# A change to a kernel

A Trainium2 kernel in raw Bass. Each change is traced through the code before it is run; then its result is given, and at the end why.

## The inputs

From the reference program:

~~~python
kernel_name = 'mk_perceiver_d1_seqx_r2_0f4abe'
~~~

The reference program's inputs, by name, type and shape:

~~~text
x: float32 [16, 64, 512]
ctx_1024: float32 [16, 512, 512]
L0_xattn_Wq: float32 [512, 512]
L0_xattn_bq: float32 [512]
L0_xattn_Wk: float32 [512, 512]
L0_xattn_bk: float32 [512]
L0_xattn_Wv: float32 [512, 512]
L0_xattn_bv: float32 [512]
L0_attn_x_proj_w: float32 [1024, 512]
L0_attn_dt_proj_w: float32 [1024, 512]
L0_attn_dt_proj_b: float32 [1024]
L0_attn_A_log: float32 [1024, 16]
L0_attn_D: float32 [1024]
L0_attn_B_proj_w: float32 [16, 512]
L0_attn_C_proj_w: float32 [16, 512]
L0_attn_conv_w: float32 [1024, 1, 4]
L0_attn_conv_b: float32 [1024]
L0_attn_out_proj_w: float32 [512, 1024]
L0_ffn_gate_weight: float32 [16, 512]
L0_ffn_e_bias: float32 [16]
L0_ffn_gate_proj: float32 [16, 256, 512]
L0_ffn_up_proj: float32 [16, 256, 512]
L0_ffn_down_proj: float32 [16, 512, 256]
~~~

## The kernel

This version passes the check below. Parts that the changes do not touch are left out, as marked.

~~~python
from contextlib import ExitStack
import concourse.bass as bass
from concourse import mybir
ALU = mybir.AluOpType
ACT = mybir.ActivationFunctionType
F32 = mybir.dt.float32
I32 = mybir.dt.int32
U32 = mybir.dt.uint32
AX_X = mybir.AxisListType.X
P = 128
D = 512
DC = D // P
T = 64
NB = 16
S_CTX = 512
KEYS = S_CTX // 2
KC = KEYS // P
G = 4
GB = NB // G
GT = GB * T
NT = GT // P
NU = 2 * GB
TI = T // 2
H = 8
DH = D // H
Q = H * TI
QB = Q // P
DI = 1024
NBK = DI // P
NS = 16
SW = NBK * GT
TAPS = 4
E = 16
TOPK = 4
I = 256
IC = I // P
NG = 4
GBS = (4, 4, 4, 4)
NGR = len(GBS)
GTS = [n * T for n in GBS]
NTS = [n // P for n in GTS]
NUS = [2 * n for n in GBS]
TILE0 = [sum(NTS[:g]) for g in range(NGR)]
UNIT0 = [sum(NUS[:g]) for g in range(NGR)]
NTILES = sum(NTS)
WAVES = ((0, 1, 2), (3,))
WAVE_OF = [w for g in range(NGR) for w in range(len(WAVES)) if g in WAVES[w]]
WTILES = [[TILE0[g] + t for g in gs for t in range(NTS[g])] for gs in WAVES]
CAP = [P * len(t) for t in WTILES]
BLOCKS = [(TOPK * c + E * (P - 1)) // P for c in CAP]
BLOCK0 = [sum(BLOCKS[:w]) for w in range(len(WAVES))]
ROWS = [E * c + b * P - TOPK * c for c, b in zip(CAP, BLOCKS)]
CLEAR_ROWS = 512
CLEARS = [(w, r, min(r + CLEAR_ROWS, ROWS[w])) for w in range(len(WAVES)) for r in range(0, ROWS[w], CLEAR_ROWS)]
CLEAR_UNITS = range(8, 16)
JMAX = max(CAP) // P
NW = 3
NX = 3
REST = 10
OUT_STEP = BLOCKS[0] - REST
EPS = 1e-5
RESET = 1e30
C_BQ = 0
C_BV = C_BQ + DC
C_DTB = C_BV + DC
C_CW = C_DTB + NBK
C_CB = C_CW + NBK * TAPS
C_D = C_CB + NBK
C_A = C_D + NBK
C_BK = C_A + NBK * NS
C_EB = C_BK + DC * H
C_T4 = C_EB + E
C_T16 = C_T4 + NG * NG
C_ID = C_T16 + E * E
C_END = C_ID + P
LEAD, TAIL, PRE = 4, 2, 2
LN_AFTER = 3
SCAN_PARTS = 4
SUMMED = range(NGR - 1)
NDEC = 3
STATS_UNIT = 3
def unit_states(g, k):
    n = NS - LEAD - TAIL - 2
    return list(range(LEAD + k * n // NUS[g + 1], LEAD + (k + 1) * n // NUS[g + 1]))
def scan_parts(q):
    n0 = 2 * SCAN_PARTS
    return [(n // SCAN_PARTS, n % SCAN_PARTS) for n in range(n0, NS * SCAN_PARTS)
            if (n - n0) * (BLOCKS[0] + 1 - REST) // (NS * SCAN_PARTS - n0) - 1 == q]
def a_jobs():
    out = [("norm", 0)] * NTS[0]
    for g in range(NGR):
# ... lines 92 to 108 left out
A_JOBS = a_jobs()
CTX_DONE = [len(A_JOBS) - A_JOBS[::-1].index(("wctx", n)) for n in range(2 * NB)]
PROBS_JOB = [A_JOBS.index(("probs", n)) + 1 for n in range(2 * NB)]
CONV_JOBS = [A_JOBS.index(("xp", g)) for g in range(NGR)]
def perceiver_block(nc, x, ctx_t, ctx_n, wq_t, wk_w, wv_t, xp_t, dt_t, bc_t, ow_t, gate_t,
                    eg_t, eu_t, ed_t, params, bc_dram, out):
    with ExitStack() as es:
        def sb(name, cols, dtype=F32, stack=es):
            return stack.enter_context(nc.sbuf_tensor(name, [P, cols], dtype))
        def sem(name):
            return es.enter_context(nc.semaphore(name))
# ... lines 120 to 123 left out
        bcT = [nrm_[0:2 * NS, 0:GTS[g]] for g in range(NGR)]
        fx_ = sb("ffn_x", NT * D)
        fx = fx_[:, :].rearrange("p (n d) -> p n d", d=D)
        xT_ = sb("normed_t", DC * GT)
        xT = [xT_[:, 0:DC * GTS[g]].rearrange("p (c t) -> p c t", c=DC) for g in range(NGR)]
# ... lines 129 to 150 left out
        cnt = sb("expert_tokens", E)
        iota = sb("iota_f32", 1 + JMAX + E * len(WAVES))
        iota_i = sb("iota", 1 + JMAX + E * len(WAVES), I32)
        IO_B, IO_J, IO_C = 0, 1, 1 + JMAX
        tab_ = sb("block_table", 4 * E + 4 + TOPK * NTILES)
        tabs = [sb(f"block_entry_{w}", 2, I32) for w in range(len(WAVES))]
        st_ = sb("stats", 6 * NTILES)
        mv_ = sb("mean_var", 2 * NT)
# ... lines 159 to 167 left out
        with ExitStack() as early:
# ... lines 169 to 177 left out
            XP = 2 * GB * (T + TAPS - 1)
# ... lines 179 to 186 left out
            QT_ = sb("queries_ctx", NU * DC * Q, stack=early)
            QT = [QT_[:, 0:NUS[g] * DC * Q].rearrange("p (u c q) -> p u c q", u=NUS[g], c=DC) for g in range(NGR)]
# ... lines 189 to 194 left out
        dlt, u = ([a.rearrange("p (k t) -> p k t", k=NBK) for a in v] for v in (del_s, u_s))
        wb_ = [sb(f"expert_w_{s}", 2 * DC * I + IC * D)[:, :] for s in range(NW)]
        w_gu = [v[:, 0:2 * DC * I].rearrange("p (g c i) -> p g c i", g=2, c=DC) for v in wb_]
        w_dn = [v[:, 2 * DC * I:].rearrange("p (c d) -> p c d", c=IC) for v in wb_]
# ... lines 199 to 203 left out
        sb("unused", DC * 2 * NS)
        xb = [sb(f"block_x_{s}", D)[:, :] for s in range(NX)]
        yb = [sb(f"block_y_{s}", D)[:, :] for s in range(NX)]
        pick_ = sb("route_pick", TOPK * 6 * E)
        sb("unused_2", 2 * SW - NX * 2 * D - TOPK * 6 * E)
        acc_last = sb("y_acc", SW)
        acc_s = [(dA[(NS * (g + 1) - 1) % NDEC] if g in SUMMED else acc_last)[:, 0:NBK * GTS[g]] for g in range(NGR)]
        acc = [v.rearrange("p (k t) -> p k t", k=NBK) for v in acc_s]
        def route_buffers(c):
            n = NT * E * E
            if c < NGR - 2:
                return hs_[:, 0:n], hs_[:, n:2 * n], hs_[:, 2 * n:2 * n + 2 * TOPK * NT * E]
            return route_[:, 0:n], route_[:, n:2 * n], pick_[:, :]
        def ffn_xT(c):
            v = pp_ if c < NGR - 2 else route_
            return v[:, 1024:1024 + DC * GTS[c]].rearrange("p (c t) -> p c t", c=DC)
        kb_dram = nc.dram_tensor("key_bias_rows", (NGR, QB, H // QB * TI, NU), F32, kind="Internal").ap()
        xd = [nc.dram_tensor(f"dispatched_{w}", (ROWS[w], D), F32, kind="Internal").ap() for w in range(len(WAVES))]
        yd = [nc.dram_tensor(f"expert_out_{w}", (BLOCKS[w] * P, D), F32, kind="Internal").ap() for w in range(len(WAVES))]
        bank = [es.enter_context(nc.psum_tensor(f"bank{i}", [P, 512], F32)) for i in range(8)]
        X = (bank[0], bank[1])
# ... lines 225 to 263 left out
        s_full = sem("scores_full")
# ... lines 265 to 279 left out
        acc_rdy = sem("y_acc_copied")
        zero_rdy = sem("zero_rows_ready")
        cleared = sem("dispatch_rows_cleared")
        cst_rdy = sem("index_constants_ready")
        fx_rdy = sem("ffn_x_ready")
# ... lines 285 to 300 left out
        QPAIRS = DC * DC // 4
        D_LAST = sum(NTS) + sum(NTS[:NGR - 1])
        D_OUT = [sum(NTS[:g + 2]) + sum(NTS[:g + 1]) for g in range(NGR)]
        class Count:
            n = 0
        def in_phase(c):
            return c < NGR - 2
        block = es.enter_context(nc.Block())
        @block.sync
        def _(sp):
            def load_ctx_t(n):
                if n < 2 * NB:
                    if n >= 2:
                        sp.wait_ge(s_full, n - 1)
                    sp.dma_start(ctxT[n % 2], ctx_t[n // 2, n % 2].rearrange("(c p) k -> p c k", p=P))\
                      .then_inc(ctxT_in[n % 2], 16)
            def load_ctx_n(n):
                if n < 2 * NB:
                    if n >= 2:
                        sp.wait_ge(a_full, CTX_DONE[n - 2])
                    rows = ctx_n[n // 2].rearrange("(j p two) d -> two p j d", p=P, two=2)
                    sp.dma_start(ctxN[n % 2], rows[n % 2]).then_inc(ctxN_in[n % 2], 16)
            def load_proj(g):
                sp.wait_ge(x1_rdy, g + 1)
                sp.dma_start(dtw, dt_t.rearrange("(c p) n -> p c n", p=P)).then_inc(dtw_in, 16)
                sp.dma_start(xp, xp_t.rearrange("(c p) n -> p c n", p=P)).then_inc(xpw_in, 16)
            def bc_of(g):
                n = 2 * NS * P
                v = bc_dram.rearrange("g s t -> (g s t)")[TILE0[g] * n:(TILE0[g] + NTS[g]) * n]
                return v.rearrange("(s t) -> s t", t=GTS[g])
            def store_bc(g):
                sp.wait_ge(bc_rdy, g + 1)
                sp.dma_start(bc_of(g), bcT[g]).then_inc(bc_out, 16)
                sp.wait_ge(bc_out, 16 * (g + 1))
            def load_bc(k):
                if k >= 2:
                    sp.wait_ge(step_done, k - 1)
                g = k // NS
                src = bc_of(g).rearrange("(w s) t -> s w t", w=2)[k % NS]
                sp.dma_start(bcs[k % 2][:, 0:2 * GTS[g]].rearrange("p (w t) -> p w t", w=2),
                             src.unsqueeze(0).to_broadcast([P, 2, GTS[g]])).then_inc(bc_in[k % 2], 16)
            def spread_key_bias(g):
                sp.wait_ge(kb_rdy, g + 1)
                rows = kb_dram[g].rearrange("b r u -> b (r u)")[:, 0:H // QB * GTS[g]]
                sp.dma_start(rows.rearrange("b (h t) -> (b h) t", h=H // QB), kb[g]).then_inc(kb_out, 16)
                sp.wait_ge(kb_out, 16 * (g + 1))
                if g >= 2:
                    sp.wait_ge(nm_rdy, UNIT0[g - 1])
                sp.dma_start(rowb_[:, g % 2 * NU * QB:g % 2 * NU * QB + NUS[g] * QB].rearrange("p (b u) -> p b u", b=QB),
                             rows.rearrange("b (p u) -> p b u", p=P)).then_inc(rowb_in, 16)
            def expert_of(w, j):
                sp.wait_ge(tab_rdy, w + 1)
                return sp.value_load(tabs[w][j:j + 1, 0:1], min_val=0, max_val=E - 1)
            def load_gate_up(w, j):
                q = BLOCK0[w] + j
                e = expert_of(w, j)
                if q >= NW:
                    sp.wait_ge(gu_full, q - NW + 1)
                for p, t in enumerate((eg_t, eu_t)):
                    sp.dma_start(wb_[q % NW][:, p * DC * I:(p + 1) * DC * I],
                                 t[bass.DynSlice(e, 1)].rearrange("o (p c) i -> p (o c i)", p=P)).then_inc(gu_in[q % NW], 16)
            def load_down(w, j):
                q = BLOCK0[w] + j
                e = expert_of(w, j)
                if q >= NW:
                    sp.wait_ge(y_full, q - NW + 1)
                sp.dma_start(wb_[q % NW][:, 2 * DC * I:],
                             ed_t[bass.DynSlice(e, 1)].rearrange("o (p c) d -> p (o c d)", p=P)).then_inc(dn_in[q % NW], 16)
            def load_block_x(w, j):
                q = BLOCK0[w] + j
                sp.wait_ge(tab_rdy, w + 1)
                row = sp.value_load(tabs[w][j:j + 1, 1:2], min_val=0, max_val=ROWS[w] - P)
                if j == 0:
                    sp.wait_ge(dispatched, 16 * TOPK * sum(len(WTILES[v]) for v in range(w + 1)))
                if q >= NX:
                    sp.wait_ge(xt_full, q - NX + 1)
                sp.dma_start(xb[q % NX], xd[w][bass.DynSlice(row, P)]).then_inc(xb_in[q % NX], 16)
            def store_block_y(w, j):
                q = BLOCK0[w] + j
                sp.wait_ge(y_rdy, q + 1)
                sp.dma_start(yd[w][j * P:(j + 1) * P], yb[q % NX]).then_inc(yb_out[q % NX], 16)
            def store_out(n, t):
                sp.wait_ge(comb_done, n + 1)
                sp.dma_start(out[t * P:(t + 1) * P], xs[:, t, :]).then_inc(out_done, 16)
# ... lines 385 to 391 left out
            load_ctx_n(0)
            sp.dma_start(wv, wv_t.rearrange("(c p) e -> p c e", p=P)).then_inc(wv_in, 16)
            sp.dma_start(xs[:, NTS[0]:, :], x_v[:, NTS[0]:, :]).then_inc(xr_in, 16)
            sp.dma_start(bcw, bc_t.rearrange("(c p) e -> p c e", p=P)).then_inc(sw_in, 16)
            sp.dma_start(gwt, gate_t.rearrange("(c p) e -> p c e", p=P)).then_inc(sw_in, 16)
            sp.dma_start(ow, ow_t.rearrange("(k p) d -> p k d", p=P)).then_inc(ow_in, 16)
            spread_key_bias(0)
            for n in range(1, NUS[0] + 1):
                load_ctx_t(n + 1)
                load_ctx_n(n)
            load_proj(0)
            store_bc(0)
            load_bc(0)
            load_bc(1)
            for g in range(NGR - 1):
                for s in range(LEAD):
                    load_bc(g * NS + s + 2)
                    if s == 1:
                        spread_key_bias(g + 1)
                for k in range(NUS[g + 1]):
                    n = UNIT0[g + 1] + k + 1
                    load_ctx_t(n + 1)
                    load_ctx_n(n)
                    for s in unit_states(g, k):
                        load_bc(g * NS + s + 2)
                for s in range(NS - TAIL, NS):
                    load_bc(g * NS + s)
                load_proj(g + 1)
                store_bc(g + 1)
                load_bc((g + 1) * NS)
                load_bc((g + 1) * NS + 1)
            sp.wait_ge(ys_rdy, NGR)
            load_bc((NGR - 1) * NS + 2)
            for w in range(len(WAVES)):
                n = BLOCKS[w]
                if w == 0:
                    for j in range(NW):
                        load_gate_up(w, j)
                        load_down(w, j)
                    for j in range(NX):
                        load_block_x(w, j)
                    load_bc((NGR - 1) * NS + 3)
                for j in range(-2, n + 1):
                    if 0 <= j + 2 < n - NX:
                        load_block_x(w, j + 2 + NX)
                    if 0 <= j + 1 < n - NW:
                        load_gate_up(w, j + 1 + NW)
                    elif 0 <= j + 1 < n and w == 0:
                        load_gate_up(1, j + 1 + NW - n)
                    if 0 <= j - 1 < n - NW:
                        load_down(w, j - 1 + NW)
                    elif 0 <= j - 1 and w == 0:
                        load_down(1, j - 1 + NW - n)
                    if 0 <= j - 1:
                        store_block_y(w, j - 1)
                    if w == 0 and j == n - 2:
                        for i in range(NX):
                            load_block_x(1, i)
                    if w == 0:
                        for state, part in scan_parts(j - 1):
                            if part == SCAN_PARTS - 1 and state + 2 < NS:
                                load_bc((NGR - 1) * NS + state + 2)
                    elif j % 2 == 0 and (j - 6) // 2 in range(len(WTILES[0])):
                        store_out((j - 6) // 2, WTILES[0][(j - 6) // 2])
            for i, t in enumerate(WTILES[1]):
                store_out(len(WTILES[0]) + i, t)
            sp.wait_ge(out_done, 16 * NTILES)
        @block.tensor
        def _(pe):
            ja, jd, norms = Count(), Count(), Count()
            ha = {}
            def job_a():
                if ja.n >= 2:
                    pe.wait_ge(a_free, ja.n - 1)
                ja.n += 1
                return bank[6 + (ja.n - 1) % 2]
            def job_d():
                if jd.n >= 2:
                    pe.wait_ge(d_free, jd.n - 1)
                jd.n += 1
                return bank[(0 if jd.n <= D_LAST else 4) + (jd.n - 1) % 2]
            def transposes(src, n):
                per = 512 // (n * P)
                for c0 in range(0, DC, per):
                    b = job_a()
                    for c in range(per):
                        for t in range(n):
                            mm = pe.transpose(b[:, (c * n + t) * P:(c * n + t + 1) * P],
                                              src[:, t, (c0 + c) * P:(c0 + c + 1) * P], ident)
                    mm.then_inc(a_full, 1)
            def norm_transposes(first, n):
                norms.n += 1
                pe.wait_ge(nrm_rdy, norms.n)
                transposes(nrm[:, first:first + n, :], n)
            def ffn_logits(c):
                n = NTS[c]
                fxT = ffn_xT(c)
                pe.wait_ge(fx_rdy, c + 1)
                transposes(fx[:, 0:n, :], n)
                b = job_a()
                pe.wait_ge(fxt_rdy, c + 1)
                for t in range(n):
                    for k in range(DC):
                        mm = pe.matmul(b[:, t * E:(t + 1) * E], fxT[:, k, t * P:(t + 1) * P], gwt[:, k, :],
                                       start=(k == 0), stop=(k == DC - 1))
                mm.then_inc(a_full, 1)
            def positions(c):
# ... lines 499 to 504 left out
                for t in range(NTS[c]):
                    o = b[:, t * E:(t + 1) * E]
                    before = [v for v in WTILES[w] if v < TILE0[c] + t]
                    for v in before:
                        pe.matmul(o, ones8[:, :].to_broadcast([P, P]), at(v), start=(v == before[0]), stop=False)
                    mm = pe.matmul(o, tri_[:, :], at(TILE0[c] + t), start=not before, stop=True)
                mm.then_inc(a_full, 1)
                if c == WAVES[w][-1]:
                    b = job_a()
                    for v in WTILES[w]:
                        mm = pe.matmul(b[:, 0:E], ones8[:, :].to_broadcast([P, P]), at(v), start=(v == WTILES[w][0]), stop=(v == WTILES[w][-1]))
                    mm.then_inc(a_full, 1)
            def attn_prep(g):
# ... lines 518 to 540 left out
                for c in range(DC):
                    for mp in range(2):
                        if mp == 0:
                            pe.wait_ge(q_free, g * QPAIRS + c)
                            pair = X
                        else:
                            pair = job_a(), job_a()
                        for k in range(2):
# ... lines 549 to 561 left out
            def start_sum(g):
                pe.wait_ge(ys_rdy, g + 1)
                for c in range(NBK * GTS[g] // 512):
                    pe.matmul(y_bank[c][:, :], ident, th_tmp[g][:, c * 512:(c + 1) * 512], start=True, stop=False)
            def sum_state(g, j):
                pe.wait_ge(step_done, g * NS + j + 1)
                for c in range(NBK * GTS[g] // 512):
                    mm = pe.matmul(y_bank[c][:, :], ident, dA[(g * NS + j) % NDEC][:, c * 512:(c + 1) * 512],
                                   start=False, stop=(j == NS - 1))
                mm.then_inc(state_summed, 1)
            def scores(g, k):
                n = UNIT0[g] + k
                pe.wait_ge(ctxT_in[n % 2], 16 * (n // 2 + 1))
                if n >= 2:
                    pe.wait_ge(p_exp, n - 1)
                for qb in range(QB):
                    o = bank[n % 2][:, qb * KEYS:(qb + 1) * KEYS]
                    for c in range(DC):
                        mm = pe.matmul(o, QT[g][:, k, c, qb * P:(qb + 1) * P], ctxT[n % 2][:, c, :],
                                       start=(c == 0), stop=(c == DC - 1))
                mm.then_inc(s_full, 1)
            def probs_t(n):
                pe.wait_ge(p_nrm, n + 1)
                b = job_a()
                for j in range(KC):
                    for qb in range(QB):
                        mm = pe.transpose(b[:, j * Q + qb * P:j * Q + (qb + 1) * P],
                                          prob[n % 2][:, qb, j * P:(j + 1) * P], ident)
                mm.then_inc(a_full, 1)
            def weighted_ctx(n):
                pe.wait_ge(a_free, PROBS_JOB[n])
                pe.wait_ge(ctxN_in[n % 2], 16 * (n // 2 + 1))
                for half in range(2):
                    b = job_a()
                    for cc in range(2):
                        c = 2 * half + cc
                        for j in range(KC):
                            mm = pe.matmul(b[:, cc * Q:(cc + 1) * Q], ctxN[n % 2][:, j, c * P:(c + 1) * P],
                                           probT[n % 2][:, j, :], start=(j == 0), stop=(j == KC - 1))
                    mm.then_inc(a_full, 1)
# ... lines 602 to 676 left out
            def block_x_t(q):
                pe.wait_ge(xb_in[q % NX], 16 * (q // NX + 1))
                if q >= 2:
                    pe.wait_ge(xt_rdy, q - 1)
                v = xb[q % NX].rearrange("t (p c) -> t c p", c=DC)
                for c in range(DC):
                    mm = pe.transpose(bank[q % 2][:, c * P:(c + 1) * P], v[:, c, :], ident)
                mm.then_inc(xt_full, 1)
            def gate_up(q):
                pe.wait_ge(xt_rdy, q + 1)
                pe.wait_ge(gu_in[q % NW], 32 * (q // NW + 1))
                if q >= 2:
                    pe.wait_ge(h_rdy, q - 1)
                o = bank[2 + q % 2][:, :].rearrange("p (g i) -> p g i", g=2)
                for c in range(DC):
                    mm = pe.matmul(o, xbT[q % 2][:, c, :], w_gu[q % NW][:, :, c, :], start=(c == 0), stop=(c == DC - 1))
                mm.then_inc(gu_full, 1)
            def hidden_t(q):
                pe.wait_ge(h_rdy, q + 1)
                b = job_a()
                v = hid[q % 2].rearrange("t (p c) -> t c p", c=IC)
                for c in range(IC):
                    mm = pe.transpose(b[:, c * P:(c + 1) * P], v[:, c, :], ident)
                mm.then_inc(a_full, 1)
                ha[q] = ja.n
            def down(q):
                pe.wait_ge(a_free, ha.pop(q))
                pe.wait_ge(dn_in[q % NW], 16 * (q // NW + 1))
                if q >= 2:
                    pe.wait_ge(y_rdy, q - 1)
                if q == OUT_STEP:
                    pe.wait_ge(d_free, jd.n)
                for c in range(IC):
                    mm = pe.matmul(bank[4 + q % 2][:, :], hidT[q % 2][:, c, :], w_dn[q % NW][:, c, :],
                                   start=(c == 0), stop=(c == IC - 1))
                mm.then_inc(y_full, 1)
# ... lines 713 to 750 left out
        def _(act):
            ja, chain, norms = Count(), Count(), Count()
            def step(ins):
                chain.n += 1
                ins.then_inc(act_step, 1)
                act.wait_ge(act_step, chain.n)
            def job_a():
                ja.n += 1
                act.wait_ge(a_full, ja.n)
                return bank[6 + (ja.n - 1) % 2]
            def norm_std(n, var=mv_, std=rstd, first=0):
                norms.n += 1
                act.wait_ge(var_rdy, norms.n)
                v = var[:, :].rearrange("p (n k) -> p n k", k=2)
                act.activation(std[:, first:first + n], v[:, first:first + n, 1], ACT.Sqrt, bias=epsc[:, 0:1])\
                   .then_inc(std_rdy, 1)
            def norm_copy(dst, n):
                flat = dst.rearrange("p c t -> p (c t)")
                for c in range(n):
                    b = job_a()
                    ins = act.activation(flat[:, c * 512:(c + 1) * 512], b[:, :], ACT.Copy)
                    ins.then_inc(a_free, 1)
            def ffn_copy(c):
                norm_copy(ffn_xT(c), NTS[c])
                act.wait_ge(a_free, ja.n)
                act.nop().then_inc(fxt_rdy, 1)
            def ffn_logits(c):
                n = NTS[c]
                b = job_a()
                if c:
                    act.wait_ge(mask_rdy, c)
                act.activation(lgs[:, 0:n * E], b[:, 0:n * E], ACT.Exp, scale=-1.0).then_inc(a_free, 1)
                act.wait_ge(a_free, ja.n)
                act.nop().then_inc(lg_rdy, 1)
# ... lines 785 to 828 left out
            def key_bias(g):
                b = job_a()
                if g:
                    act.wait_ge(kb_out, 16 * g)
                act.activation(kb[g].rearrange("p (i u) -> p u i", u=NUS[g]), b[0:H, 0:GTS[g]].rearrange("p (u i) -> p u i", u=NUS[g]), ACT.Copy).then_inc(a_free, 1)
                act.wait_ge(a_free, ja.n)
                act.nop().then_inc(kb_rdy, 1)
            def exps(n):
                act.wait_ge(nm_rdy, n + 1)
                if n >= 2:
                    act.wait_ge(a_full, PROBS_JOB[n - 2])
                for qb in range(QB):
                    ins = act.activation(prob[n % 2][:, qb, :], bank[n % 2][:, qb * KEYS:(qb + 1) * KEYS], ACT.Exp,
                                         bias=nmax[:, n % 2 * QB + qb:n % 2 * QB + qb + 1],
                                         accum_out=rsum[:, n % 2 * QB + qb:n % 2 * QB + qb + 1])
                ins.then_inc(p_exp, 1)
            def normalise(n):
                act.wait_ge(sum_rdy, n + 1)
                for qb in range(QB):
                    ins = act.activation(prob[n % 2][:, qb, :], prob[n % 2][:, qb, :], ACT.Copy,
                                         scale=rsum[:, n % 2 * QB + qb:n % 2 * QB + qb + 1])
                ins.then_inc(p_nrm, 1)
            def keep_ctx(g, k):
                for half in range(2):
                    b = job_a()
                    act.activation(QT[g][:, k, 2 * half:2 * half + 2, :].rearrange("p c q -> p (c q)"), b[:, :], ACT.Copy)\
                       .then_inc(a_free, 1)
            def copy_probs(n):
                b = job_a()
                if n >= 2:
                    act.wait_ge(a_full, CTX_DONE[n - 2])
                act.activation(probT[n % 2].rearrange("p j q -> p (j q)"), b[:, :], ACT.Copy).then_inc(a_free, 1)
            def attn_end(g):
                for m in range(DC):
                    b = job_a()
                    o = qT[g][:, m, :].rearrange("p (b i two) -> p b i two", two=2, i=TI)
                    act.activation(o, b[:, 0:GTS[g]].rearrange("p (b two i) -> p b i two", two=2, i=TI), ACT.Identity,
                                   bias=par[:, C_BV + m:C_BV + m + 1]).then_inc(a_free, 1)
            def proj_bc(g):
                b = job_a()
                if g:
                    act.wait_ge(bc_out, 16 * g)
                act.activation(bcT[g], b[0:2 * NS, 0:GTS[g]], ACT.Copy).then_inc(a_free, 1)
                act.wait_ge(a_free, ja.n)
                act.nop().then_inc(bc_rdy, 1)
            def proj_dt(g, k0):
                b = job_a()
                gt = GTS[g]
                for k in range(2):
                    ins = act.activation(dlt[g][:, k0 + k, :], b[:, k * gt:(k + 1) * gt], ACT.Identity,
                                         bias=par[:, C_DTB + k0 + k:C_DTB + k0 + k + 1])
                ins.then_inc(a_free, 1)
# ... lines 881 to 894 left out
            def softplus_exp(g):
                act.wait_ge(a_free, CONV_JOBS[g])
                step(act.activation(sp_tmp[g], del_s[g], ACT.Abs))
                act.activation(sp_tmp[g], sp_tmp[g], ACT.Exp, scale=-1.0).then_inc(act_step, 1)
                chain.n += 1
            def softplus_ln(g):
                act.wait_ge(act_step, chain.n)
                act.activation(sp_tmp[g], sp_tmp[g], ACT.Ln, bias=1.0).then_inc(sp_rdy, 1)
            def silu(g):
                act.wait_ge(conv_done, (g + 1) * NBK // 2)
                act.activation(th_tmp[g], u_s[g], ACT.Tanh, scale=0.5).then_inc(tanh_rdy, 1)
            def y_start(g):
                act.wait_ge(dl_rdy, g + 1)
                o = (th_tmp if g in SUMMED else acc_s)[g]
                for k in range(NBK):
                    at = slice(k * GTS[g], (k + 1) * GTS[g])
                    ins = act.activation(o[:, at], th_tmp[g][:, at], ACT.Copy, scale=par[:, C_D + k:C_D + k + 1])
                ins.then_inc(ys_rdy, 1)
                act.wait_ge(ys_rdy, g + 1)
            def copy_sum(g):
                act.wait_ge(state_summed, NS * (g + 1))
                for c in range(NBK * GTS[g] // 512):
                    ins = act.activation(acc_s[g][:, c * 512:(c + 1) * 512], y_bank[c][:, :], ACT.Copy)
                ins.then_inc(acc_rdy, 1)
            def decay_buffer_free(n):
                last, j = divmod(n - NDEC, NS)
                if last not in SUMMED:
                    act.wait_ge(scan_rd, n - NDEC + 1)
                elif j < NS - 1:
                    act.wait_ge(state_summed, n - NDEC + 1)
                else:
                    act.wait_ge(d_full, D_OUT[last])
            def scan_decay(g, j, first=0, end=NBK):
                n = g * NS + j
                gt = GTS[g]
                if j == 0 and first == 0:
                    act.wait_ge(dl_rdy, g + 1)
                if n >= NDEC and first == 0:
                    decay_buffer_free(n)
                for k in range(first, end):
                    c = C_A + k * NS + j
                    ins = act.activation(dA[n % NDEC][:, k * gt:(k + 1) * gt], dlt[g][:, k, :], ACT.Exp,
                                         scale=par[:, c:c + 1])
                if end == NBK:
                    ins.then_inc(da_rdy, 1)
            def attention_units(g):
                for k in range(NUS[g]):
                    n = UNIT0[g] + k
                    now = [s + 2 for s in unit_states(g - 1, k)] if g > 0 else []
                    if n == STATS_UNIT:
                        norm_std(NTILES - NTS[0], mv1_, rstd1, NTS[0])
# ... lines 946 to 959 left out
            def projections(g):
                late = list(range(NS - TAIL + 1, NS)) if g > 0 else []
                norm_std(NTS[g])
                norm_copy(xT[g], NTS[g])
# ... lines 964 to 980 left out
            def block_x_t(q):
                act.wait_ge(xt_full, q + 1)
                act.activation(xbT[q % 2].rearrange("p c t -> p (c t)"), bank[q % 2][:, :], ACT.Copy).then_inc(xt_rdy, 1)
            def gate_tanh(q):
                act.wait_ge(gu_full, q + 1)
                act.activation(hid[q % 2], bank[2 + q % 2][:, 0:I], ACT.Tanh, scale=0.5).then_inc(th_rdy, 1)
            def keep_y(q):
                act.wait_ge(y_full, q + 1)
                if q >= NX:
                    act.wait_ge(yb_out[q % NX], 16 * (q // NX))
                act.activation(yb[q % NX], bank[4 + q % 2][:, :], ACT.Copy).then_inc(y_rdy, 1)
            def hidden_t(q):
                b = job_a()
                act.activation(hidT[q % 2].rearrange("p c t -> p (c t)"), b[:, 0:I], ACT.Copy).then_inc(a_free, 1)
# ... lines 995 to 1046 left out
            experts(1)
        @block.vector
        def _(dve):
            jd, chain, norms, stats = Count(), Count(), Count(), Count()
            def step(ins):
                chain.n += 1
                ins.then_inc(dve_step, 1)
                dve.wait_ge(dve_step, chain.n)
            def job_d():
                jd.n += 1
                dve.wait_ge(d_full, jd.n)
                return bank[(0 if jd.n <= D_LAST else 4) + (jd.n - 1) % 2]
            def norm_stats(tile0, n, var=mv_, std=rstd, first=0):
                for t in range(n):
                    step(dve.bn_stats(st_[:, 6 * t:6 * t + 6], xs[:, tile0 + t, :]))
                for t in range(n):
                    ins = dve.bn_aggr(var[:, 2 * (first + t):2 * (first + t) + 2], st_[:, 6 * t:6 * t + 6])
                stats.n += 1
                ins.then_inc(var_rdy, 1)
                dve.wait_ge(std_rdy, stats.n)
                step(dve.reciprocal(std[:, first:first + n], std[:, first:first + n]))
            def norm_apply(tile0, n, slot, var=mv_, std=rstd, first=0):
                for t in range(n):
                    q = first + t
                    ins = dve.tensor_scalar(nrm[:, slot + t, :], xs[:, tile0 + t, :], var[:, 2 * q:2 * q + 1],
                                            std[:, q:q + 1], ALU.subtract, ALU.mult)
                norms.n += 1
                ins.then_inc(nrm_rdy, 1)
                dve.wait_ge(nrm_rdy, norms.n)
            def norm(g):
                norm_stats(TILE0[g], NTS[g])
                norm_apply(TILE0[g], NTS[g], 0)
            def ffn_norm(c):
                norm_stats(TILE0[c], NTS[c])
                if c:
                    dve.wait_ge(dispatched, 16 * TOPK * TILE0[c])
                else:
                    dve.wait_ge(cleared, 16 * len(CLEARS))
                for t in range(NTS[c]):
                    ins = dve.tensor_scalar(fx[:, t, :], xs[:, TILE0[c] + t, :], mv_[:, 2 * t:2 * t + 1],
                                            rstd[:, t:t + 1], ALU.subtract, ALU.mult)
                ins.then_inc(fx_rdy, 1)
                dve.wait_ge(fx_rdy, c + 1)
            def neg_max(g, k):
                n = UNIT0[g] + k
                nm = nmax[:, n % 2 * QB:(n % 2 + 1) * QB]
                add = rowb[g][:, k, :]
                dve.wait_ge(s_full, n + 1)
                step(dve.tensor_reduce(nm, bank[n % 2][:, :].rearrange("p (b k) -> p b k", b=QB), AX_X, ALU.max, negate=True))
                if k == 0:
                    dve.wait_ge(rowb_in, 16 * (g + 1))
                step(dve.tensor_tensor(nm, nm, add, ALU.subtract))
                dve.tensor_tensor(nm, nm, add, ALU.add).then_inc(nm_rdy, 1)
            def add_tiles(g):
                for t in range(NTS[g]):
                    b = job_d()
                    tile = xs[:, TILE0[g] + t, :]
                    dve.tensor_tensor(tile, tile, b[:, :], ALU.add).then_inc(d_free, 1)
                dve.wait_ge(d_free, jd.n)
            def conv_pads(g):
                for s in range(2):
                    ins = dve.memset(xi[g][s][:, :, 0:TAPS - 1], 0.0)
                ins.then_inc(pad_rdy, 1)
            def conv(g, k0):
                n = g * NBK // 2 + k0 // 2
                dve.wait_ge(a_free, CONV_JOBS[g] + k0 // 2 + 1)
                for q in range(TAPS - 1):
                    for kk in range(2):
                        k = k0 + kk
                        v = u[g][:, k, :].rearrange("p (b t) -> p b t", t=T)
                        w = par[:, C_CW + k * TAPS + q:C_CW + k * TAPS + q + 1]
                        src = xi[g][n % 2][:, kk * GBS[g]:(kk + 1) * GBS[g], q:q + T]
                        ins = dve.scalar_tensor_tensor(out=v, in0=src, scalar=w, in1=v, op0=ALU.mult, op1=ALU.add)
                    if q < TAPS - 2:
                        step(ins)
                ins.then_inc(conv_done, 1)
            def scan_inputs(g):
                d = del_s[g]
                dve.wait_ge(sp_rdy, g + 1)
                step(dve.scalar_tensor_tensor(out=d, in0=d, scalar=0.0, in1=sp_tmp[g], op0=ALU.max, op1=ALU.add))
                dve.wait_ge(tanh_rdy, g + 1)
                step(dve.scalar_tensor_tensor(out=th_tmp[g], in0=th_tmp[g], scalar=1.0, in1=u_s[g],
                                              op0=ALU.add, op1=ALU.mult))
                step(dve.scalar_tensor_tensor(out=u_s[g], in0=th_tmp[g], scalar=0.5, in1=d,
                                              op0=ALU.mult, op1=ALU.mult))
                first = d.rearrange("p (m t) -> p m t", t=T)[:, :, 0:1]
                dve.memset(first, RESET).then_inc(dl_rdy, 1)
                dve.wait_ge(dl_rdy, g + 1)
            def invert_sums(n):
                dve.wait_ge(p_exp, n + 1)
                rs = rsum[:, n % 2 * QB:(n % 2 + 1) * QB]
                dve.reciprocal(rs, rs).then_inc(sum_rdy, 1)
            def scan_step(g, j, parts=range(SCAN_PARTS)):
# ... lines 1140 to 1143 left out
                h3 = h.rearrange("p (k t) -> p k t", k=NBK)
                bs, cs = (bcs[n % 2][:, w * gt:(w + 1) * gt].unsqueeze(1).to_broadcast([P, NBK, gt]) for w in range(2))
                if 0 in parts:
                    dve.wait_ge(bc_in[n % 2], 16 * (n // 2 + 1))
# ... lines 1148 to 1163 left out
            def rank(out, v, n, tie, c):
# ... lines 1165 to 1168 left out
                for t in range(nt):
                    mine = v[:, t, :].unsqueeze(2).to_broadcast([P, n, n])
                    other = v[:, t, :].unsqueeze(1).to_broadcast([P, n, n])
                    dve.tensor_tensor(gt[:, t], other, mine, ALU.is_gt)
                    ins = dve.tensor_tensor(eq[:, t], other, mine, ALU.is_equal)
                step(ins)
                ties = tie.unsqueeze(1).to_broadcast([P, nt, n * n])
                flat = [r.rearrange("p (t q) -> p t q", t=nt) for r in (rk1, rk2)]
                step(dve.tensor_tensor(flat[1], flat[1], ties, ALU.mult))
                step(dve.tensor_tensor(flat[0], flat[0], flat[1], ALU.add))
                step(dve.tensor_reduce(out, rk1.rearrange("p (r j) -> p r j", j=n), AX_X, ALU.add))
            def route(c):
# ... lines 1181 to 1184 left out
                tie4, tie16 = par[:, C_T4:C_T4 + NG * NG], par[:, C_T16:C_T16 + E * E]
                eb = par[:, C_EB:C_EB + E].unsqueeze(1).to_broadcast([P, nt, E])
                dve.wait_ge(lg_rdy, c + 1)
                step(dve.tensor_scalar(s_, lg, 1.0, None, ALU.add))
# ... lines 1189 to 1202 left out
                step(dve.tensor_scalar(m[1], m[1], 2.0, None, ALU.is_lt))
                step(dve.tensor_tensor(f, f, m[1].unsqueeze(2).to_broadcast([P, nt * NG, E // NG]), ALU.mult))
                rank(r_, tiles(f_), E, tie16, c)
                mask = mask_[:, TILE0[c] * E:TILE0[c] * E + n]
# ... lines 1207 to 1213 left out
                step(dve.tensor_scalar(den, den, 0.5, None, ALU.mult))
                step(dve.tensor_tensor(tiles(s_), tiles(s_), den.unsqueeze(2).to_broadcast([P, nt, E]), ALU.mult))
            def slots(c):
                nt, w = NTS[c], WAVE_OF[c]
                n = nt * E
                tiles = lambda v: v[:, 0:n].rearrange("p (t e) -> p t e", t=nt)
                rnk = rank_[:, TILE0[c] * E:TILE0[c] * E + n]
                start = iota[:, IO_C + w * E:IO_C + (w + 1) * E].unsqueeze(1).to_broadcast([P, nt, E])
                pick_c = route_buffers(c)[2]
                pick = [pick_c[:, v * TOPK * n:(v + 1) * TOPK * n].rearrange("p (t k e) -> p t k e", t=nt, k=TOPK) for v in range(2)]
# ... lines 1224 to 1237 left out
            def block_table(w):
# ... lines 1239 to 1243 left out
                dve.wait_ge(cnt_rdy, w + 1)
                step(dve.tensor_tensor(full, cnt[:, :].unsqueeze(2).to_broadcast([P, E, nj]),
                                       iota[:, IO_J:IO_J + nj].unsqueeze(1).to_broadcast([P, E, nj]), ALU.is_gt))
                step(dve.tensor_reduce(nblk, full, AX_X, ALU.add))
                lower = pick_c[:, 0:E * E].rearrange("p (i j) -> p i j", i=E)
                step(dve.tensor_tensor(lower, par[:, C_T16:C_T16 + E * E].rearrange("p (i j) -> p i j", i=E),
                                       nblk.unsqueeze(1).to_broadcast([P, E, E]), ALU.mult))
                step(dve.tensor_reduce(base, lower, AX_X, ALU.add))
                step(dve.tensor_tensor(last, base, nblk, ALU.add))
# ... lines 1253 to 1264 left out
            def out_slots(w):
                base, moved = tab_[:, E:2 * E], tab_[:, 2 * E:3 * E]
                t0, nt = WTILES[w][0], len(WTILES[w])
                pick = route_buffers(WAVES[w][-1])[2][:, 0:nt * TOPK * E].rearrange("p (t k e) -> p t k e", t=nt, k=TOPK)
                rnk = rank_[:, t0 * E:(t0 + nt) * E].rearrange("p (t e) -> p t e", t=nt)
# ... lines 1270 to 1272 left out
                for k in range(TOPK):
                    ins = dve.scalar_tensor_tensor(out=pick[:, :, k, :], in0=rnk, scalar=float(k),
                                                   in1=moved.unsqueeze(1).to_broadcast([P, nt, E]), op0=ALU.is_equal, op1=ALU.mult)
                step(ins)
                far = tab_[:, 4 * E + 4:4 * E + 4 + nt * TOPK]
# ... lines 1278 to 1281 left out
            def hidden(q):
                b = bank[2 + q % 2]
                dve.wait_ge(th_rdy, q + 1)
                o = hid[q % 2]
                step(dve.scalar_tensor_tensor(out=o, in0=o, scalar=1.0, in1=b[:, 0:I], op0=ALU.add, op1=ALU.mult))
                dve.tensor_tensor(o, o, b[:, I:2 * I], ALU.mult).then_inc(h_rdy, 1)
            def combine(n, t):
                dve.wait_ge(yg_in[n % 2], 16 * TOPK * (n // 2 + 1))
                tile = xs[:, t, :]
                for k in range(TOPK):
                    c = t * TOPK + k
                    ins = dve.scalar_tensor_tensor(out=tile, in0=yg_[n % 2][:, k, :], scalar=wk[:, c:c + 1], in1=tile,
                                                   op0=ALU.mult, op1=ALU.add)
                    if k < TOPK - 1:
                        step(ins)
                ins.then_inc(comb_done, 1)
            dve.memset(epsc[:, :], EPS)
            dve.memset(hs_[:, 0:P], 1.0)
            dve.memset(ones8[:, :], 1.0).then_inc(ones_rdy, 1)
            dve.memset(fx_[:, :], 0.0).then_inc(zero_rdy, 1)
            conv_pads(0)
            dve.wait_ge(par_in, 16)
# ... lines 1304 to 1372 left out
            route(NGR - 2)
            scan_step(NGR - 1, 0, parts=(2, 3))
            slots(NGR - 2)
            block_table(0)
            out_slots(0)
            scan_step(NGR - 1, 1)
            for w in range(len(WAVES)):
                q0, n = BLOCK0[w], BLOCKS[w]
                for j in range(-1, n):
                    if j + 1 < n:
                        hidden(q0 + j + 1)
                    if w == 0:
                        for state, part in scan_parts(j):
                            scan_step(NGR - 1, state, parts=(part,))
                        if j == OUT_STEP:
                            add_tiles(NGR - 1)
                            ffn_norm(NGR - 1)
                        if j == OUT_STEP + 1:
                            route(NGR - 1)
                        if j == OUT_STEP + 3:
                            slots(NGR - 1)
                            block_table(1)
                            out_slots(1)
                    elif j >= 2 and j % 2 == 0 and (j - 2) // 2 in range(len(WTILES[0])):
                        combine((j - 2) // 2, WTILES[0][(j - 2) // 2])
            for i, t in enumerate(WTILES[1]):
                combine(len(WTILES[0]) + i, t)
        @block.gpsimd
        def _(pool):
            pool.iota(iota_i[:, IO_B:IO_B + 1], [[1, 1]], base=0, channel_multiplier=1)
            pool.iota(iota_i[:, IO_J:IO_J + JMAX], [[P, JMAX]], base=0, channel_multiplier=0)
            for w in range(len(WAVES)):
                pool.iota(iota_i[:, IO_C + w * E:IO_C + (w + 1) * E], [[CAP[w], E]], base=0, channel_multiplier=0)
            pool.wait_ge(ones_rdy, 1)
            pool.affine_select(tri_[:, :], hs_[:, 0:P], [[1, P]], ALU.is_gt, 0.0, base=0, channel_multiplier=-1)\
                .then_inc(cst_rdy, 1)
            pool.wait_ge(zero_rdy, 1)
            for i, (w, first, end) in enumerate(CLEARS):
                n = CLEAR_UNITS[i * len(CLEAR_UNITS) // len(CLEARS)]
                pool.wait_ge(s_full, n)
                v = xd[w][first:end].rearrange("(p r) d -> p r d", p=P)
                pool.dma_start(v, fx_[:, 0:D].unsqueeze(1).to_broadcast([P, (end - first) // P, D])).then_inc(cleared, 16)
            pool.wait_ge(cleared, 16 * len(CLEARS))
            def dispatch(c):
                pool.wait_ge(slot_rdy, c + 1)
                for t in range(NTS[c]):
                    for k in range(TOPK):
                        i = (TILE0[c] + t) * TOPK + k
                        pool.indirect_dma_start(xd[WAVE_OF[c]], bass.IndirectOffsetOnAxis(slot[:, i:i + 1].bitcast(U32), 0),
                                                fx[:, t, :], None).then_inc(dispatched, 16)
            def collect(n, w, t):
                if n >= 2:
                    pool.wait_ge(comb_done, n - 1)
                for k in range(TOPK):
                    i = t * TOPK + k
                    pool.indirect_dma_start(yg_[n % 2][:, k, :], None, yd[w],
                                            bass.IndirectOffsetOnAxis(yslot[:, i:i + 1].bitcast(U32), 0))\
                        .then_inc(yg_in[n % 2], 16)
            for c in range(NGR):
                dispatch(c)
            for w in range(len(WAVES)):
                end = BLOCK0[w] + BLOCKS[w]
                pool.wait_ge(yslot_rdy, w + 1)
                for s in range(NX):
                    pool.wait_ge(yb_out[s], 16 * len(range(s, end, NX)))
                for i, t in enumerate(WTILES[w]):
                    collect(w * len(WTILES[0]) + i, w, t)
def kernel(**inputs):
    import numpy as np
    import concourse.bacc as bacc
    from concourse.bass_utils import run_bass_kernel_spmd
    a = {k: np.asarray(v) for k, v in inputs.items()}
    def cols(v, n):
        return v.reshape(n, P, -1).transpose(1, 0, 2).reshape(P, -1)
    bk = np.zeros((P, DC, H), np.float32)
    for m in range(DC):
        for hh in range(2):
            bk[hh * DH:(hh + 1) * DH, m, 2 * m + hh] = a["L0_xattn_bk"][m * P + hh * DH:m * P + (hh + 1) * DH]
    tie = [np.broadcast_to(np.tril(np.ones((n, n), np.float32), -1).reshape(1, -1), (P, n * n)) for n in (NG, E)]
# ... lines 1452 to 1471 left out
    for name, v in data.items():
        v = np.ascontiguousarray(v)
        arrays[f"in_{name}"] = v
        args.append(nc.dram_tensor(f"in_{name}", v.shape, F32, kind="ExternalInput").ap())
    args.append(nc.dram_tensor("bc_scratch", (G, 2 * NS, GT), F32, kind="Internal").ap())
    args.append(nc.dram_tensor("out_0", (G * GT, D), F32, kind="ExternalOutput").ap())
# ... lines 1478 to 1481 left out
~~~

## The check

Each version is built for the chip and then run in the instruction-level simulator with its race detector on. The run must end, and the outputs must be finite and agree with the reference within bounds. A version can fail by a data race, a semaphore race, a deadlock, NaN or inf, wrong values, a read of memory that it has not written, or a refusal by the build. The simulator fills memory that was never written with NaN and refuses most reads of bytes that still belong to an earlier tile.

## Change 1, to the kernel above

~~~diff
--- before.py
+++ after.py
@@ -1080,8 +1080,6 @@
                 norm_stats(TILE0[c], NTS[c])
                 if c:
                     dve.wait_ge(dispatched, 16 * TOPK * TILE0[c])
-                else:
-                    dve.wait_ge(cleared, 16 * len(CLEARS))
                 for t in range(NTS[c]):
                     ins = dve.tensor_scalar(fx[:, t, :], xs[:, TILE0[c] + t, :], mv_[:, 2 * t:2 * t + 1],
                                             rstd[:, t:t + 1], ALU.subtract, ALU.mult)
@@ -1406,13 +1404,6 @@
             pool.wait_ge(ones_rdy, 1)
             pool.affine_select(tri_[:, :], hs_[:, 0:P], [[1, P]], ALU.is_gt, 0.0, base=0, channel_multiplier=-1)\
                 .then_inc(cst_rdy, 1)
-            pool.wait_ge(zero_rdy, 1)
-            for i, (w, first, end) in enumerate(CLEARS):
-                n = CLEAR_UNITS[i * len(CLEAR_UNITS) // len(CLEARS)]
-                pool.wait_ge(s_full, n)
-                v = xd[w][first:end].rearrange("(p r) d -> p r d", p=P)
-                pool.dma_start(v, fx_[:, 0:D].unsqueeze(1).to_broadcast([P, (end - first) // P, D])).then_inc(cleared, 16)
-            pool.wait_ge(cleared, 16 * len(CLEARS))
             def dispatch(c):
                 pool.wait_ge(slot_rdy, c + 1)
                 for t in range(NTS[c]):
~~~

### Trace

1. The diff, hunk by hunk.
- Hunk 1, `ffn_norm` on VectorE: removes the `c == 0` wait `dve.wait_ge(cleared, 16 * len(CLEARS))` ahead of the writes to `fx[:, t, :]`. Touches `cleared`, `fx_`.
- Hunk 2, GpSimd block: removes `pool.wait_ge(zero_rdy, 1)`, the loop of `s_full` waits and zero-filling DMAs from `fx_[:, 0:D]` into `xd[w]`, and the closing `pool.wait_ge(cleared, ...)`. Touches `xd[0]`, `xd[1]`, `fx_`, `zero_rdy`, `s_full`, `cleared`.

2. Can a wait be left unmet? The two printed waits on `cleared` go together with its increments. `zero_rdy` is still raised once and has no printed waiter. `s_full` only loses a waiter. No printed wait loses its supplier.

3. Hunk 1: is the write to `fx` still ordered? The removed wait kept `ffn_norm(0)` from overwriting `fx_` while the clearing DMAs read it, and those readers are gone. The earlier writer is `dve.memset(fx_[:, :], 0.0)` on the same engine. `norm_stats` runs `step(...)` between the two, and each step waits on `dve_step` for a later VectorE instruction. That closes it.

4. Is `dispatch` still ordered on GpSimd? It begins with `pool.wait_ge(slot_rdy, c + 1)`, and `slots(c)` follows `route(c)` on VectorE. `route` waits `lg_rdy`, which follows the logits, which follow `pe.wait_ge(fx_rdy, c + 1)`. So `fx` is complete before the scatter reads it. The order of clear before scatter has nothing left to order.

5. Sizes of `xd`. GTS = 256, NTS = 2 per group, WTILES = 6 tiles and 2 tiles, CAP = [768, 256].
- BLOCKS[0] = (3072 + 2032) // 128 = 39; BLOCKS[1] = (1024 + 2032) // 128 = 23.
- ROWS[0] = 12288 + 4992 − 3072 = 14208; ROWS[1] = 4096 + 2944 − 1024 = 6016.
- CLEARS held 28 + 12 = 40 DMAs and covered every row.
- `xd` is `kind="Internal"`, so no input fills it.

6. Who writes `xd` now? The only printed writer is `pool.indirect_dma_start(xd[WAVE_OF[c]], ..., fx[:, t, :], None)`. Each moves 128 rows, TOPK = 4 per tile. Wave 0 gets 6 × 4 × 128 = 3072 rows of 14208. Wave 1 gets 1024 rows of 6016. The iota `[[CAP[w], E]]` gives expert e a start of e × CAP[w], so each expert's region holds its tokens and unwritten rows after them.

7. Who reads `xd`? `load_block_x`: `sp.dma_start(xb[q % NX], xd[w][bass.DynSlice(row, P)])`, always 128 whole rows. Wave 0 loads j = 0, 1, 2 first, then j + 2 + NX for j = −2 to 33, which is 3 to 38: 39 blocks, 4992 rows. Wave 1 loads 0 to 2 at `j == n - 2`, then 3 to 22: 23 blocks, 2944 rows.

8. Can the reads stay inside written rows? `block_table` and `slots` are partly left out, so the value of `row` is not printed. The printed part counts `nblk` as `cnt > j × 128` summed over j, the ceiling of cnt / 128. An expert whose count is no multiple of 128 therefore has a partial last block, whose tail rows no scatter writes. With 3072 picks over 16 experts, about 192 each, all 16 counts landing on multiples of 128 is not credible. The DMA reads never-written DRAM, which the simulator holds as NaN.

9. How far does the NaN go? q = 0 may be a full block; a partial one comes early in wave 0. The DMA carries NaN rows into `xb`. `block_x_t` on TensorE transposes them, and ScalarE copies `bank[q % 2]` to `xbT`. `gate_up` contracts over features, so the NaN stays in the PSUM partitions of the padding tokens. `gate_tanh`, `hidden`, `down` and `keep_y` carry it on, and `store_block_y` writes it to padding rows of `yd`. `collect` gathers only the rows that `yslot` names, which belong to real tokens. If the transpose is evaluated as a product with `ident`, NaN × 0 spreads across tokens and reaches `out`; otherwise `out` may stay finite while NaN passes through every expert stage.

10. Weighing. No race or deadlock shows in the printed lines. The certain fault on every schedule is the read in `load_block_x` of `xd` rows that only the removed DMAs wrote. That read comes first in time. By the stated rule, though, the simulator refuses most reads of bytes of an earlier tile and fills never-written memory with NaN, and `xd` is plain DRAM with no earlier tile. The load should then go through, and the failure is expected as NaN in `xb` and the expert stages behind it. A refusal at the read is the next candidate, and a pass needs the NaN to stay in padding rows unnoticed.

Verdict before the run: it produces NaN or inf (chance of passing: 15 in 100).

### Result

The version produced NaN or inf.

~~~text
NonfiniteError: dispatched_0 has 65536 nan elements, 100%
~~~

## Why change 1 failed

Another version passed the same check. Against the failing version:

~~~diff
--- before.py
+++ after.py
@@ -52,7 +52,7 @@
 ROWS = [E * c + b * P - TOPK * c for c, b in zip(CAP, BLOCKS)]
 CLEAR_ROWS = 512
 CLEARS = [(w, r, min(r + CLEAR_ROWS, ROWS[w])) for w in range(len(WAVES)) for r in range(0, ROWS[w], CLEAR_ROWS)]
-CLEAR_UNITS = range(8, 16)
+CLEAR_FROM = 8
 JMAX = max(CAP) // P
 NW = 3
 NX = 3
@@ -425,11 +425,13 @@
             for w in range(len(WAVES)):
                 n = BLOCKS[w]
                 if w == 0:
-                    for j in range(NW):
+                    load_gate_up(w, 0)
+                    load_down(w, 0)
+                    for j in range(NX):
+                        load_block_x(w, j)
+                    for j in range(1, NW):
                         load_gate_up(w, j)
                         load_down(w, j)
-                    for j in range(NX):
-                        load_block_x(w, j)
                     load_bc((NGR - 1) * NS + 3)
                 for j in range(-2, n + 1):
                     if 0 <= j + 2 < n - NX:
@@ -1080,6 +1082,8 @@
                 norm_stats(TILE0[c], NTS[c])
                 if c:
                     dve.wait_ge(dispatched, 16 * TOPK * TILE0[c])
+                else:
+                    dve.wait_ge(cleared, 16 * len(CLEARS))
                 for t in range(NTS[c]):
                     ins = dve.tensor_scalar(fx[:, t, :], xs[:, TILE0[c] + t, :], mv_[:, 2 * t:2 * t + 1],
                                             rstd[:, t:t + 1], ALU.subtract, ALU.mult)
@@ -1404,6 +1408,14 @@
             pool.wait_ge(ones_rdy, 1)
             pool.affine_select(tri_[:, :], hs_[:, 0:P], [[1, P]], ALU.is_gt, 0.0, base=0, channel_multiplier=-1)\
                 .then_inc(cst_rdy, 1)
+            pool.wait_ge(zero_rdy, 1)
+            pool.wait_ge(s_full, CLEAR_FROM)
+            for i, (w, first, end) in enumerate(CLEARS):
+                if i:
+                    pool.wait_ge(cleared, 16 * i)
+                v = xd[w][first:end].rearrange("(p r) d -> p r d", p=P)
+                pool.dma_start(v, fx_[:, 0:D].unsqueeze(1).to_broadcast([P, (end - first) // P, D])).then_inc(cleared, 16)
+            pool.wait_ge(cleared, 16 * len(CLEARS))
             def dispatch(c):
                 pool.wait_ge(slot_rdy, c + 1)
                 for t in range(NTS[c]):
~~~

The change removed the only printed DMAs that fill `xd[w]` beyond what `dispatch` scatters. Wave 0 scatters 6 × 4 × 128 = 3072 rows, while `load_block_x` always loads `BLOCKS[0]` = 39 blocks, 4992 rows, through `xd[w][bass.DynSlice(row, P)]`.

The message counts 65536 = 128 × 512 elements, the size of one such load and also of one scatter in `dispatch`, all NaN. It names no instruction. One candidate is the load of a spare block: `ROWS[0]` holds 14208 − 12288 = 1920 rows, 15 blocks, past the expert regions. `row` is set in left-out lines, and nothing printed shows why no partly filled block was reported first.

The rule comes from the check and the message: never-written memory holds NaN, and the run stops on it at `dispatched_0`. The same load stands in the passing kernel, where the zero fill protected it.

The passing version restores the `pool.dma_start` zero fill of all 40 `CLEARS`, started at `CLEAR_FROM`. `pool.wait_ge(cleared, 16 * len(CLEARS))` orders it before `dispatch`, and the wait in `ffn_norm` keeps `fx_` zero until it ends. This is a cure, since every row is written.

Harm on a chip is unsettled and not run: the Trainium skill, "TensorE: Matmul & The Clock Gate", describes a transpose as a matmul with identity but does not say whether stale padding rows reach other tokens.

The trace in hindsight. Steps 6 and 7 decided it: 3072 rows written, 4992 read; both counts hold.

Step 10 is not borne out in "The load should then go through" and is false in expecting the failure as "NaN in `xb` and the expert stages behind it": the run stopped with the NaN counted in `dispatched_0`.

Step 8 rested on left-out lines of `block_table` and on a guess about expert counts. It blamed "a partial last block", while the message reports 128 × 512 elements, 100% NaN, a wholly unwritten block. The message shows nothing of the spread followed in step 9, so its doubt about the transpose stays open. The result settles that NaN is reported without reaching `out`.

To carry over. When a change removes a zero fill of an internal DRAM buffer, count the rows that the scatter writes against the rows that fixed-size block loads read, spare blocks included.
